# A change to a kernel

A Trainium2 kernel in Tile. Each change is traced through the code before it is run; then its result is given, and at the end why.

## The inputs

From the reference program:

~~~python
kernel_name = 'mk_recurrent_d4_jaxref_r8_87f695'
~~~

The reference program's inputs, by name, type and shape:

~~~text
L0_attn_x: float32 [4, 1024, 128]
L0_attn_W_in: float32 [384, 128]
L0_attn_W_zxbcdt: float32 [772, 128]
L0_attn_conv_w: float32 [512, 4]
L0_attn_conv_b: float32 [512]
L0_attn_dt_bias: float32 [4]
L0_attn_A_log: float32 [4]
L0_attn_D_param: float32 [4]
L0_attn_norm_pre_w: float32 [128]
L0_attn_norm_gated_w: float32 [256]
L0_attn_W_out: float32 [128, 256]
L0_ffn_w_gate: float32 [352, 128]
L0_ffn_w_up: float32 [352, 128]
L0_ffn_w_down: float32 [128, 352]
L1_attn_Wq: float32 [8, 8]
L1_attn_bq: float32 [8]
L1_attn_Wk: float32 [8, 8]
L1_attn_bk: float32 [8]
L1_attn_Wv: float32 [8, 8]
L1_attn_bv: float32 [8]
L1_ffn_router_w: float32 [128, 8]
L1_ffn_w1: float32 [8, 128, 256]
L1_ffn_w3: float32 [8, 128, 256]
L1_ffn_w2: float32 [8, 256, 128]
L2_attn_rms_w: float32 [128]
L2_attn_in_proj_w: float32 [128, 800]
L2_attn_in_proj_b: float32 [800]
L2_attn_conv_w: float32 [256, 4]
L2_attn_conv_b: float32 [256]
L2_attn_gate_w: float32 [256, 112]
L2_attn_gate_b: float32 [112]
L2_attn_log_dt_scale: float32 [16]
L2_attn_Q_w: float32 [256, 256]
L2_attn_readout_w: float32 [32, 256]
L2_attn_out_w: float32 [256, 128]
L2_attn_gn_w: float32 [256]
L2_attn_gn_b: float32 [256]
L2_attn_D_param: float32 [256]
L2_ffn_gate_w: float32 [8, 128]
L2_ffn_expert_bias: float32 [8]
L2_ffn_w_up: float32 [8, 176, 128]
L2_ffn_w_down: float32 [8, 128, 176]
L2_ffn_shared_w_up: float32 [176, 128]
L2_ffn_shared_w_down: float32 [128, 176]
L3_attn_Wq: float32 [128, 128]
L3_attn_Wk: float32 [128, 128]
L3_attn_Wv: float32 [128, 128]
L3_attn_Wp: float32 [128, 128]
L3_attn_bp: float32 [128]
L3_attn_rel_embed: float32 [256, 128]
L3_ffn_w_gate: int32 [384, 128]
L3_ffn_w_up: int32 [384, 128]
L3_ffn_w_down: int32 [128, 384]
~~~

## The kernel

This version passes the check below. Parts that the changes do not touch are left out, as marked.

~~~python
from contextlib import ExitStack
import numpy as np
import concourse.bass as bass
import concourse.tile as tile
from concourse import mybir
from concourse._compat import with_exitstack
F32 = mybir.dt.float32
BF16 = mybir.dt.bfloat16
I32 = mybir.dt.int32
AF = mybir.ActivationFunctionType
ALU = mybir.AluOpType
AX = mybir.AxisListType
PSUM = bass.MemoryType.PSUM
DRAM = bass.MemoryType.DRAM
P = 128
NB = 4
T = 1024
NT = 8
D = 128
def _constants():
    i = np.arange(P)
    row, col = i[:, None], i[None, :]
    parts = []
    def rows(a):
        a = np.asarray(a, np.float32)
        return np.ascontiguousarray(np.broadcast_to(a.reshape(1, -1), (P, a.size)))
    parts.append(("ident", np.eye(P)))
    parts.append(("tri", row <= col))
    parts.append(("neg_ssd", np.where(col >= row, 0.0, -1e30)))
    parts.append(("tril", col < row))
# ... lines 31 to 39 stand in the diff
    ang = (np.arange(T, dtype=np.float32)[:, None] * inv_freq[None, :]).astype(np.float32)
    tile_major = lambda a: a.reshape(NT, P, 4).transpose(1, 0, 2).reshape(P, NT * 4)
    parts.append(("cos", tile_major(np.cos(ang))))
    parts.append(("sin", tile_major(np.sin(ang))))
    parts.append(("kinv", rows(1.0 / np.arange(1, 17))))
    parts.append(("kidx", rows(np.arange(1, 17))))
    parts.append(("before", rows(np.tril(np.ones((8, 8)), -1))))
    parts.append(("freqs", rows(np.float32(1.0) / np.power(np.float32(10000.0), np.arange(16, dtype=np.float32) / np.float32(16.0)))))
    pick = np.zeros((P, 8, P))
    for e in range(8):
        pick[e, e, :] = 1.0
    parts.append(("pick", pick.reshape(P, -1)))
    at, where = 0, {}
    for name, a in parts:
        where[name] = (at, a.shape[1])
        at += a.shape[1]
    return np.concatenate([np.asarray(a, np.float32) for _, a in parts], axis=1), where
CONST, CONST_AT = _constants()
def weave(*parts):
    at = [[0.0, n, gen, 1.0 / steps] for n, (gen, steps) in enumerate(parts)]
    while at:
        first = min(at)
        if next(first[2], at) is at:
            at.remove(first)
        first[0] += first[3]
def drain(gen):
    for _ in gen:
        pass
class Kit:
    def __init__(self, tc, const_sb):
# ... lines 70 to 72 left out
        self.ident = self.c("ident")
    def c(self, name):
        at, n = CONST_AT[name]
        return self.const_sb[:, at : at + n]
    def copy(self, out, in_):
        self.n_copy += 1
        if self.n_copy % 2:
            self.nc.vector.tensor_copy(out, in_)
        else:
            self.nc.scalar.copy(out, in_)
    def transpose_tiles(self, ps, tag, sources, dst, evac=None):
        for at in range(0, len(sources), 4):
            group = sources[at : at + 4]
            pt = ps.tile([P, 4, P], F32, tag=tag, name="pt")
            for n, src in enumerate(group):
                self.nc.tensor.transpose(pt[:, n, :], src, self.ident)
            (evac or self.copy)(
                dst[:, at * P : (at + len(group)) * P],
                pt[:, : len(group), :].rearrange("p n c -> p (n c)"),
            )
    def layernorm(self, pool, x, out, eps, n_tiles=NT):
        nc = self.nc
        st = pool.tile([P, n_tiles, 6], F32, tag="ln_st", name="ln_st")
        mv = pool.tile([P, n_tiles, 2], F32, tag="ln_mv", name="ln_mv")
        rs = pool.tile([P, n_tiles], F32, tag="ln_rs", name="ln_rs")
        for t in range(n_tiles):
            nc.vector.bn_stats(st[:, t, :], x[:, t, :])
            nc.vector.bn_aggr(mv[:, t, :], st[:, t, :])
        nc.scalar.activation(rs, mv[:, :, 1], AF.Sqrt, bias=eps)
        nc.vector.reciprocal(rs, rs)
        off = pool.tile([P, n_tiles], F32, tag="ln_off", name="ln_off")
        nc.vector.scalar_tensor_tensor(off, mv[:, :, 0], -1.0, rs, op0=ALU.mult, op1=ALU.mult)
        for t in range(n_tiles):
            nc.scalar.activation(out[:, t, :], x[:, t, :], AF.Identity, bias=off[:, t : t + 1], scale=rs[:, t : t + 1])
# ... lines 107 to 111 left out
        nc.scalar.activation(e, e, AF.Exp, scale=-1.0)
        nc.scalar.activation(e, e, AF.Ln, bias=1.0)
        nc.vector.scalar_tensor_tensor(out, x, 0.0, e, op0=ALU.max, op1=ALU.add)
    def fp4(self, pool, x, out, n_blocks, rows=P, tag=""):
# ... lines 116 to 118 left out
        wide = lambda a: a.unsqueeze(2).to_broadcast([rows, n_blocks, 16])
        amax, scale, rs = small("amax"), small("scale"), small("rs")
# ... lines 121 to 127 left out
        sign = b
# ... lines 129 to 138 left out
        half = amax
# ... lines 140 to 142 left out
    def top2(self, pool, score, n_tiles, tag):
# ... lines 144 to 148 left out
        before = self.c("before").rearrange("p (e j) -> p e j", j=8)
# ... lines 150 to 153 left out
        flat = lambda a: a.rearrange("p t e j -> p t (e j)")
        wide = self.c("before").unsqueeze(1).to_broadcast([P, n_tiles, 64])
# ... lines 156 to 158 left out
        two = pool.tile([P, n_tiles, 8], F32, tag=tag + "_two", name="two")
        nc.vector.tensor_scalar(two, rank, 2.0, None, op0=ALU.is_lt)
        return two
    def update(self, x, s, g):
        self.nc.gpsimd.tensor_tensor(s, s, g, ALU.mult)
        self.nc.gpsimd.tensor_tensor(x, x, s, ALU.add)
# ... lines 165 to 170 left out
    nc, W = k.nc, {}
# ... lines 172 to 188 left out
        W[name] = w.tile([P, 4], F32, tag=name, name=name)
        bcast_row(nc, nc.sync, W[name], I[src])
    for name, src in (("fg", "L0_ffn_w_gate"), ("fu", "L0_ffn_w_up")):
        W[name] = raw.tile([P, 3, D], F32, tag=name, name=name)
# ... lines 193 to 197 left out
def prepare0(k, w, W, ps):
# ... lines 199 to 201 left out
    k.transpose_tiles(ps, "tr", [W["win"]], W["winT"])
    W["zdtT"] = w.tile([P, 260], F32, tag="zdtT", name="zdtT")
    W["xbcT"] = w.tile([P, 512], F32, tag="xbcT", name="xbcT")
    k.transpose_tiles(ps, "tr", [W["wzx"][:, c, :] for c in (0, 1)], W["zdtT"], one_scale)
    k.transpose_tiles(ps, "tr", [W["wzx"][:, c, :] for c in (2, 3, 4, 5)], W["xbcT"], one_scale)
    pt = ps.tile([P, 512], F32, tag="tr", name="pt")
# ... lines 208 to 217 left out
    with k.tc.tile_pool(name="q0", bufs=1) as qp:
        for name in ("fg", "fu"):
            W[name + "T"] = w.tile([P, 352], F32, tag=name + "T", name=name + "T")
# ... lines 221 to 224 left out
            drain(k.fp4(qp, third, third, 8, rows=96, tag="s"))
            pt = ps.tile([P, 512], F32, tag="tr", name="pt")
# ... lines 227 to 233 left out
        pt = ps.tile([P, 512], F32, tag="tr", name="pt")
# ... lines 235 to 238 left out
HT = NT // 2
def layer0(k, W, x_all, eps5, ps):
    nc, tc = k.nc, k.tc
    with tc.tile_pool(name="l0c", bufs=1) as keep, tc.tile_pool(name="l0", bufs=2) as p1, tc.tile_pool(name="l0d", bufs=2) as p2:
# ... lines 243 to 246 left out
        units = [(half, b) for half in range(2) for b in range(NB)]
# ... lines 248 to 250 left out
            xn = p2.tile([P, HT, D], F32, tag="xn", name="xn")
# ... lines 252 to 258 left out
        now = start(*units[0])
        drain(upto(now[3]))
# ... lines 261 to 270 left out
    xnT = p1.tile([P, HT * P], F32, tag="xnT", name="xnT")
    k.transpose_tiles(ps, "tr", [xn[:, t, :] for t in range(HT)], xnT)
# ... lines 273 to 280 left out
    wide = lambda name: k.c(name)[:, 16 * half : 16 * half + 16].rearrange("p (t f) -> p t f", f=4).unsqueeze(2).to_broadcast([P, 4, 16, 4])
# ... lines 282 to 294 left out
    nc.scalar.activation(ss, ss, AF.Sqrt, bias=eps5, scale=1.0 / D)
# ... lines 296 to 300 left out
    k.transpose_tiles(ps, "tr", [hq[:, t, :] for t in range(HT)], hT)
# ... lines 302 to 318 left out
        xp = p2.tile([P, 3 + HT * P], F32, tag="xp", name="xp")
# ... lines 320 to 337 left out
        pt = ps.tile([P, 4, P], F32, tag="tr", name="pt")
# ... lines 339 to 357 left out
    wide = lambda a: a.unsqueeze(2).to_broadcast([P, 16, 64])
# ... lines 359 to 361 left out
        heads = xs[:, t, :].rearrange("p (h d) -> p h d", d=64)
# ... lines 363 to 367 left out
        at = slice(c * P, (c + 1) * P)
        pr = ps.tile([P, 4, P], F32, tag="mm", name="pr")
# ... lines 370 to 380 left out
        py = ps.tile([P, 512], F32, tag="mm", name="py")
# ... lines 382 to 417 left out
    nc.scalar.activation(ss2, ss2, AF.Sqrt, bias=eps5, scale=1.0 / 256)
# ... lines 419 to 421 left out
        k.transpose_tiles(ps, "tr", [sz[:, t, 0:P], sz[:, t, P:256]], yT.rearrange("p c n -> p (c n)"))
        po = ps.tile([P, 512], F32, tag="o", name="po")
# ... lines 424 to 435 left out
        k.transpose_tiles(ps, "tr", [xq[:, 0, :], xq[:, 1, :]], xqT)
# ... lines 437 to 447 left out
        yield from k.fp4(p2, blocks(hm), blocks(hm), 44, tag="h")
        yield
        po = ps.tile([P, 4, D], F32, tag="o", name="po")
        for t in range(2):
            pt = ps.tile([P, 4, P], F32, tag="tr", name="pt")
# ... lines 453 to 464 left out
    nc, W = k.nc, {}
# ... lines 466 to 468 left out
    W["bias"] = w.tile([P, 3, 16, 8], F32, tag="bias1", name="bias1")
# ... lines 470 to 495 left out
def layer1(k, W, x_all, eps5, ps):
    nc, tc = k.nc, k.tc
    with tc.tile_pool(name="l1", bufs=1) as p1, tc.tile_pool(name="l1d", bufs=2) as p2:
# ... lines 499 to 501 left out
        units = [(half, b) for half in range(2) for b in range(NB)]
# ... lines 503 to 505 left out
            xn = p2.tile([P, HT, D], F32, tag="xn", name="xn")
            k.layernorm(p2, x, xn, eps5, HT)
            xnT = p2.tile([P, HT * P], F32, tag="xnT", name="xnT")
            k.transpose_tiles(ps, "tr", [xn[:, t, :] for t in range(HT)], xnT)
# ... lines 510 to 514 left out
                k.transpose_tiles(ps, "tr", [masked], maskedT)
# ... lines 516 to 520 left out
        now = start(*units[0])
        drain(upto(now[3]))
# ... lines 523 to 558 left out
def heads1(k, W, p1, p2, ps, xnT, maskedT, s, keep):
    nc = k.nc
    R = 4 * 16
# ... lines 562 to 570 left out
        heads = lambda n: qkv[:, t, n, :].rearrange("p (h d) -> p h d", d=8)
# ... lines 572 to 578 left out
    rows = lambda a: a.rearrange("p (r n) -> p r n", n=16)
    wide = lambda a: a.unsqueeze(2).to_broadcast([P, R, 16])
    srt = yield from sort16(k, p2, scf, R)
    new = lambda name: p2.tile([P, R * 16], F32, tag=name, name=name)
# ... lines 583 to 623 left out
def moe1(k, W, p1, p2, ps, xnT, g):
# ... lines 625 to 630 left out
    two = k.top2(p2, logit, HT, "m1")
# ... lines 632 to 641 left out
    for e in range(8):
# ... lines 643 to 652 left out
        po = ps.tile([P, 4, D], F32, tag="o", name="po")
# ... lines 654 to 663 left out
def load2(k, w, raw, I):
    nc, W = k.nc, {}
    a = lambda name: I["L2_attn_" + name]
    f = lambda name: I["L2_ffn_" + name]
    def new(name, shape, src, dtype=F32):
        W[name] = w.tile(shape, dtype, tag=name, name=name)
        nc.sync.dma_start(out=W[name], in_=src)
# ... lines 671 to 676 left out
    new("qw", [P, 2, 256], a("Q_w").rearrange("(c p) n -> p c n", p=P))
    new("outw", [P, 2, D], a("out_w").rearrange("(c p) n -> p c n", p=P))
    new("cw", [P, 2, 4], a("conv_w").rearrange("(c p) k -> p c k", p=P))
    W["ro"] = w.tile([P, 256], F32, tag="ro", name="ro")
    for b in range(NB):
# ... lines 682 to 685 left out
        W[name] = w.tile([P, n], F32, tag=name, name=name)
        col_load(nc, nc.sync, W[name], a(src))
    for name, src, n in (("vb", a("in_proj_b")[768:800], 32), ("gb", a("gate_b"), 112), ("ldt", a("log_dt_scale"), 16)):
        W[name] = w.tile([P, n], F32, tag=name, name=name)
# ... lines 690 to 699 left out
def prepare2(k, w, W, ps):
    nc = k.nc
    W["upT"] = w.tile([P, 8 * 176], BF16, tag="upT", name="upT")
# ... lines 703 to 705 left out
    W["gateT"] = w.tile([P, 8], F32, tag="gateT", name="gateT")
    up, dn, sup = W["up"], W["dn"], W["sup"]
    k.transpose_tiles(ps, "tr", [up[:, c, :] for c in range(11)], W["upT"])
    for e in range(9):
        pt = ps.tile([P, 2, P], F32, tag="tr", name="pt")
        nc.tensor.transpose(pt[:, 0, :], dn[:, e, 0:128], k.ident)
        nc.tensor.transpose(pt[0:48, 1, :], dn[:, e, 128:176], k.ident)
        dst = W["dnT"][:, e] if e < 8 else W["sdnT"]
        k.copy(dst[:, 0, :], pt[:, 0, :])
        k.copy(dst[0:48, 1, :], pt[0:48, 1, :])
    pt = ps.tile([P, 184], F32, tag="tr", name="pt")
    nc.tensor.transpose(pt[:, 0:128], sup[:, 0, :], k.ident)
    nc.tensor.transpose(pt[:, 128:176], sup[0:48, 1, :], k.ident[0:48, 0:48])
    nc.tensor.transpose(pt[:, 176:184], W["gate8"], k.ident[0:8, 0:8])
    k.copy(W["supT"], pt[:, 0:176])
    k.copy(W["gateT"], pt[:, 176:184])
    W["outd"] = w.tile([P, 2, D], F32, tag="outd", name="outd")
# ... lines 723 to 729 stand in the diff
        wide = lambda name: dram.tile([P, NB * NT, D], F32, tag=name, name=name)
        xd, rd, gd = wide("xd"), wide("rd"), wide("gd")
        szd = dram.tile([P, 2, NB * T], F32, tag="szd", name="szd")
        kd = dram.tile([256, NB * T], F32, tag="kd", name="kd")
        qd = dram.tile([256, NB * T], F32, tag="qd", name="qd")
        small = lambda name, shape=(P, 512): keep.tile(list(shape), F32, tag=name, name=name)
        cosp, sinp, outg = small("cosp"), small("sinp"), small("outg")
        coef = {name: small(name) for name in ("bias0", "bias1", "scale", "decay")}
        o = small("o", (P, T))
        late = ExitStack()
        with tc.tile_pool(name="l2g", bufs=1, side="right") as gp:
            raw = {
                "V": gp.tile([P, 32, 32], F32, tag="V", name="V"),
                "G": gp.tile([P, 7, 32, 16], F32, tag="G", name="G"),
                "N": gp.tile([P, 2, 32, 16], F32, tag="N", name="N"),
            }
            with tc.tile_pool(name="l2p", bufs=1) as p1, tc.tile_pool(name="l2pd", bufs=2) as p2:
                xn = p1.tile([P, NB * NT, D], F32, tag="xn", name="xn")
                for b in range(NB):
                    k.layernorm(p2, x_all[:, tokens(b), :], xn[:, tokens(b), :], eps5)
                    nc.sync.dma_start(out=xd[:, tokens(b), :], in_=xn[:, tokens(b), :])
                project2(k, W, p1, p2, ps, xn, rd, szd, kd, qd, raw)
            f1 = late.enter_context(tc.tile_pool(name="l2f", bufs=1))
            f2 = late.enter_context(tc.tile_pool(name="l2fd", bufs=2))
            experts = experts2(k, W, f1, f2, ps, xd, gd)
            with tc.tile_pool(name="l2m", bufs=1) as mp:
                gates2(k, W, mp, ps, raw, cosp, sinp, outg, coef, experts)
        with late, tc.tile_pool(name="l2s1", bufs=1) as p1, tc.tile_pool(name="l2s", bufs=2) as p2, \
                tc.tile_pool(name="l2sd", bufs=2, space=DRAM) as dram2:
            scan2(k, p1, p2, ps, dram2, kd, qd, coef, o, experts)
        with tc.tile_pool(name="l2o", bufs=2) as p2:
            retT = p2.tile([P, T], F32, tag="retT", name="retT")
            retrieve2(k, p2, ps, o, cosp, sinp, outg, retT)
            for b in range(NB):
                sz = p2.tile([P, 2, T], F32, tag="szb", name="szb")
                nc.sync.dma_start(out=sz, in_=szd[:, :, b * T : (b + 1) * T])
                g = p2.tile([P, NT, D], F32, tag="g", name="g")
                nc.sync.dma_start(out=g, in_=gd[:, tokens(b), :])
                resid = p2.tile([P, NT, D], F32, tag="resid", name="resid")
# ... lines 769 to 774 stand in the diff
        if b < NB:
            xn = p1.tile([P, NT, D], F32, tag="xn", name="xn")
            nc.scalar.dma_start(out=xn, in_=xd[:, b * NT : (b + 1) * NT, :])
            return xn
    xn = load(0)
    for b in range(NB):
        xnT = p1.tile([P, T], F32, tag="xnT", name="xnT")
        k.transpose_tiles(ps, "tr", [xn[:, t, :] for t in range(NT)], xnT)
        xn = load(b + 1)
        yield
        g = p1.tile([P, NT, D], F32, tag="g", name="g")
        yield from moe2(k, W, p1, p2, ps, xnT, g)
        nc.scalar.dma_start(out=gd[:, b * NT : (b + 1) * NT, :], in_=g)
def moe2(k, W, p1, p2, ps, xnT, g):
    nc = k.nc
    pl = ps.tile([P, 64], F32, tag="o", name="pl")
    for t in range(NT):
        nc.tensor.matmul(pl[:, 8 * t : 8 * t + 8], xnT[:, t * P : (t + 1) * P], W["gateT"], start=True, stop=True)
# ... lines 793 to 795 left out
    nc.vector.tensor_tensor(biased, score, W["ebias"].unsqueeze(1).to_broadcast([P, NT, 8]), ALU.add)
    two = k.top2(p1, biased, NT, "m2")
    nc.vector.tensor_tensor(score, score, two, ALU.mult)
    yield
    for half in range(2):
        tok = slice(half * 512, (half + 1) * 512)
        pt = ps.tile([P, 4, P], F32, tag="tr", name="pt")
        for t in range(4):
            nc.tensor.transpose(pt[0:8, t, :], score[:, 4 * half + t, :], k.ident)
        sT = p2.tile([8, 512], F32, tag="sT", name="sT")
        k.copy(sT, pt[0:8].rearrange("p n c -> p (n c)"))
        yield
        h = p1.tile([P, 8, 2, 512], BF16, tag="h", name="h")
        def weighted(e):
# ... lines 810 to 812 left out
            nc.vector.tensor_tensor(xin, xnT[:, tok], pb, ALU.mult)
            return xin
        ahead = weighted(0)
        for e in range(8):
            yield
            xin, ahead = ahead, weighted(e + 1) if e < 7 else None
            for c, n in ((0, 128), (1, 48)):
                ph = ps.tile([P, 512], F32, tag="mm", name="ph")
                first = e * 176 + c * 128
                nc.tensor.matmul(ph[0:n], W["upT"][:, first : first + n], xin, start=True, stop=True)
# ... lines 823 to 832 left out
        po = ps.tile([P, 4, D], F32, tag="o", name="po")
# ... lines 834 to 842 left out
def project2(k, W, p1, p2, ps, xn, rd, szd, kd, qd, raw):
# ... lines 844 to 852 left out
    for b in range(NB):
        xg = p1.tile([P, 2, 3 + T], F32, tag="xg", name="xg")
        nc.vector.memset(xg[:, :, 0:3], 0.0)
        for half in range(2):
            tok = slice(b * T + half * 512, b * T + half * 512 + 512)
# ... lines 858 to 862 left out
            k.transpose_tiles(ps, "tr", [xr[:, n, :] for n in range(4)], xrT, weigh)
# ... lines 864 to 868 left out
            kk = p2.tile([P, 2, 512], F32, tag="kk", name="kk")
# ... lines 870 to 872 left out
            for c in range(2):
                at = 3 + half * 512
# ... lines 875 to 895 left out
            for n, t in enumerate(tiles):
                part = slice(n * P, (n + 1) * P)
                at = n * 8 + half * 4 + b
                pv = ps.tile([P, 304], F32, tag="o", name="pv")
# ... lines 900 to 919 left out
    new = lambda name: mp.tile([P, 512], F32, tag=name, name=name)
    G = [raw["G"][:, n].rearrange("p t h -> p (t h)") for n in range(7)]
    heads = lambda a: a.rearrange("p (t h) -> p t h", h=16)
# ... lines 923 to 943 left out
    nc.scalar.activation(det, ah, AF.Square, bias=1.0)
# ... lines 945 to 972 left out
    k.transpose_tiles(ps, "tr", block(c), pc)
    next(beside, None)
    k.transpose_tiles(ps, "tr", block(s), psn)
# ... lines 976 to 1001 left out
    k.transpose_tiles(ps, "tr", block(qc), cosp)
    next(beside, None)
    k.transpose_tiles(ps, "tr", block(qs), sinp)
# ... lines 1005 to 1032 left out
        k.transpose_tiles(ps, "tr", block(src), coef[name])
CH = 8
# ... lines 1035 to 1042 left out
    new = lambda name, shape: p1.tile(shape, F32, tag=name, name=name)
# ... lines 1044 to 1051 left out
    gp.tensor_tensor(pre, pre, coef["scale"], ALU.mult)
# ... lines 1053 to 1055 left out
        first = v if n == 0 else gp
# ... lines 1057 to 1070 left out
        gp.tensor_tensor(F, F, coef["scale"][:, cols].unsqueeze(1).to_broadcast([P, CH - 1, P]), ALU.mult)
# ... lines 1072 to 1105 left out
def scan2(k, p1, p2, ps, dram, kd, qd, coef, o, beside):
    nc = k.nc
    v = nc.vector
    whole = p1.tile([P, 512 // CH], F32, tag="whole", name="whole")
# ... lines 1110 to 1124 left out
    st = ps.tile([P, 512], F32, tag="st", name="st")
    S = st[:, 256:273]
    v.memset(S[:, 0:16], 0.0)
    v.memset(S[:, 16:17], 1.0)
    last = None
    def states(i, w):
        nonlocal last
        at = slice(i * P, (i + 1) * P)
        kt, qt = p2.tile([P, 16, P], F32, tag="kt", name="kt"), p1.tile([P, 16, P], F32, tag="qt", name="qt")
        for dst, src in ((kt, kd), (qt, qd)):
# ... lines 1135 to 1150 left out
            more = p2.tile([P, 16], F32, tag="first", name="first")
# ... lines 1152 to 1154 left out
        flat = lambda a: a.rearrange("p d t -> p (d t)")
        v.tensor_tensor_scan(flat(hist), flat(mz), flat(hist), 0.0, ALU.mult, ALU.add)
        last = p2.tile([P, 16], F32, tag="last", name="last")
# ... lines 1158 to 1161 left out
    before = None
    for i in range(NT):
# ... lines 1164 to 1166 left out
        for c in range(NC):
            if c % (NC // 2) == 0:
                part = slice(c * CH, c * CH + P // 2)
                ktc, kdc = p2.tile([P, 17, P // 2], F32, tag="ktc", name="ktc"), p2.tile([P, 16, P // 2], F32, tag="kdc", name="kdc")
                for s in range(2):
                    row = slice(64 * s, 64 * s + 64)
# ... lines 1173 to 1192 left out
        before = states(i, w)
        next(before)
    for _ in range(3):
        next(before, None)
    for _ in beside:
        pass
def retrieve2(k, p2, ps, o, cosp, sinp, outg, retT):
    nc = k.nc
    O = p2.tile([P, 8, 2, 64], F32, tag="O", name="O")
    k.transpose_tiles(ps, "tr", [o[:, (n % 2 * 4 + n // 2) * P :][:, 0:P] for n in range(NT)], O.rearrange("p a s c -> p (a s c)"))
    wide = lambda a: a.rearrange("p (a c) -> p a c", c=64)
# ... lines 1204 to 1212 left out
    tiles = [ret[:, 2 * tt4 + half].rearrange("p c s -> p (c s)") for half in range(2) for tt4 in range(4)]
    k.transpose_tiles(ps, "tr", tiles, retT)
def out2(k, W, p2, ps, b, retT, sz, resid, eps5):
    nc = k.nc
    y = p2.tile([P, 2, T], F32, tag="y", name="y")
    st = p2.tile([P, 2, 2, 6], F32, tag="st", name="st")
    mv = p2.tile([P, 2, 2], F32, tag="mv", name="mv")
    rows = slice(32 * b, 32 * b + 32)
    for c in range(2):
        for half in range(2):
            tok = slice(half * 512, (half + 1) * 512)
# ... lines 1224 to 1230 left out
    flat = p2.tile([P, 4], F32, tag="flat", name="flat")
# ... lines 1232 to 1238 left out
    scale = p2.tile([P, 2], F32, tag="scale", name="scale")
    shift = p2.tile([P, 2], F32, tag="shift", name="shift")
    nc.scalar.activation(scale, pm[:, 2:4], AF.Sqrt, bias=eps5)
    nc.vector.reciprocal(scale, scale)
    nc.vector.tensor_tensor(scale, scale, W["gnw"], ALU.mult)
    nc.vector.tensor_tensor(shift, scale, pm[:, 0:2], ALU.mult)
    nc.vector.tensor_tensor(shift, W["gnb"], shift, ALU.subtract)
    for c in range(2):
        nc.vector.tensor_scalar(y[:, c, :], y[:, c, :], scale[:, c : c + 1], shift[:, c : c + 1], op0=ALU.mult, op1=ALU.add)
        nc.gpsimd.tensor_tensor(y[:, c, :], y[:, c, :], sz[:, c, :], ALU.mult)
    for half in range(2):
        po = ps.tile([P, 4, D], F32, tag="o", name="po")
        for t in range(4):
            at = (4 * half + t) * P
            for c in range(2):
                nc.tensor.matmul(po[:, t, :], y[:, c, at : at + P], W["outw"][:, c, :], start=(c == 0), stop=(c == 1))
        r = resid[:, 4 * half : 4 * half + 4, :]
        nc.vector.tensor_tensor(r, r, po, ALU.add)
INV3 = 1.0 / 8 ** 0.5
def load3(k, w, I):
    nc, W = k.nc, {}
    for name in ("Wq", "Wk", "Wv", "Wp"):
# ... lines 1261 to 1264 left out
    W["rel"] = w.tile([P, 2, D], F32, tag="rel", name="rel")
    nc.sync.dma_start(out=W["rel"], in_=I["L3_attn_rel_embed"].rearrange("(c p) d -> p c d", p=P))
# ... lines 1267 to 1273 left out
    return a.rearrange("p (i j r) -> p i j r", j=4, r=32)[:, :, :, 0:8]
def heads_of(a):
    return a.rearrange("p (i j d) -> p i j d", j=4, d=8)
def prepare3(k, w, W, ps):
    nc = k.nc
    new = lambda name, shape: w.tile(shape, F32, tag=name, name=name)
    for name in ("Wq", "Wk"):
        W[name + "T"] = new(name + "T", [P, 512])
        nc.vector.memset(W[name + "T"], 0.0)
        pt = ps.tile([P, P], F32, tag="tr", name="pt")
# ... lines 1284 to 1292 stand in the diff
    with k.tc.tile_pool(name="pad3", bufs=1) as rp:
        pad = rp.tile([P, 2, 512], F32, tag="pad", name="pad")
        nc.vector.memset(pad, 0.0)
        for c in range(2):
            for i in range(4):
                nc.gpsimd.tensor_copy(spread(pad[:, c, :])[:, i], heads_of(W["rel"][:, c, :])[:, i])
        for i in range(4):
            k.transpose_tiles(ps, "tr", [pad[:, c, i * P : (i + 1) * P] for c in (0, 1)], W["emb"][:, i, :])
        e0 = rp.tile([P, 4], F32, tag="e0", name="e0")
        nc.vector.tensor_copy(e0, W["emb"][:, :, 0])
        for i in range(4):
            nc.vector.tensor_scalar(W["emb"][:, i, :], W["emb"][:, i, :], e0[:, i : i + 1], None, op0=ALU.subtract)
        nc.vector.tensor_scalar(W["emb"][:, :, 0], e0, -1.0, None, op0=ALU.mult)
        for name in ("gate", "up", "down"):
            f = rp.tile([P, 3, D], F32, tag="f" + name, name="f" + name)
# ... lines 1308 to 1438 stand in the diff
    low = [p2.tile([P, 3], F32, tag=f"low{j}", name="low") for j in range(4)]
    least = [3e38] * 4
    plain = max(0, t - 4) * P
    for first in range(0, n, 512):
        last = min(first + 512, n)
# ... lines 1444 to 1450 stand in the diff
            if first < plain:
                nc.vector.tensor_scalar(
                    neg[:, 0:plain], sc[:, j, 0:plain], -INV3, None, op0=ALU.mult, op1=ALU.min, accum_out=m[:, 0:1]
                )
                least[j] = m[:, 0:1]
            begin = max(first, plain)
            slot = 4 - t + begin // P
# ... lines 1458 to 1497 stand in the diff
            tag: stack.enter_context(tc.tile_pool(name=f"{name}_{tag}", bufs=n, space=PSUM)) for tag, n in bufs.items()
        }
    def tile(self, shape, dtype, tag, name):
        return self.pools[tag].tile(shape, dtype, tag=tag, name=name)
@with_exitstack
def tile_kernel(ctx: ExitStack, tc: tile.TileContext, I, out):
    nc = tc.nc
    const = ctx.enter_context(tc.tile_pool(name="const", bufs=1))
    n_const = CONST_AT["pick"][0]
    const_sb = const.tile([P, n_const], F32, tag="const_sb", name="const_sb")
    nc.sync.dma_start(out=const_sb, in_=I["const"][:, 0:n_const])
# ... lines 1509 to 1515 stand in the diff
        ps = PsumTags(st, tc, {"mm": 4, "tr": 2, "o": 2}, "ps0")
        with tc.tile_pool(name="raw0", bufs=1) as raw0:
            W = load0(k, w0, raw0, I)
            src = I["L0_attn_x"].rearrange("b (t p) d -> p b t d", p=P)
            for b in range(NB):
                nc.sync.dma_start(out=x_all[:, b * NT : (b + 1) * NT, :], in_=src[:, b])
            W1 = load1(k, w1, I)
            prepare0(k, w0, W, ps)
        layer0(k, W, x_all, eps5, ps)
    with tc.tile_pool(name="w2", bufs=1) as w2:
        with tc.tile_pool(name="raw2", bufs=1) as raw2:
            W2 = load2(k, w2, raw2, I)
            with ExitStack() as st:
                ps = PsumTags(st, tc, {"mm": 4, "tr": 2, "o": 2}, "ps1")
                prepare1(k, w1, W1, ps)
                layer1(k, W1, x_all, eps5, ps)
            right.close()
            st2 = ExitStack()
# ... lines 1534 to 1547 stand in the diff
    nc = bacc.Bacc("TRN2", target_bir_lowering=False, num_devices=1)
    arrays, I = {}, {}
    for name, a in list(inputs.items()) + [("const", CONST)]:
        a = np.ascontiguousarray(a)
        arrays[f"in_{name}"] = a
        I[name] = nc.dram_tensor(f"in_{name}", a.shape, mybir.dt.from_np(a.dtype), kind="ExternalInput").ap()
    out = nc.dram_tensor("out_0", (NB, T, D), F32, kind="ExternalOutput").ap()
    with tile.TileContext(nc) as tc:
        tile_kernel(tc, I, out)
    r = run_bass_kernel_spmd(nc, [arrays], core_ids=[0])
    return r.results[0]["out_0"]
~~~

## The check

Each version is built for the chip and then run in the instruction-level simulator with its race detector on. The run must end, and the outputs must be finite and agree with the reference within bounds. A version can fail by a data race, a semaphore race, a deadlock, NaN or inf, wrong values, a read of memory that it has not written, or a refusal by the build. The simulator fills memory that was never written with NaN and refuses most reads of bytes that still belong to an earlier tile. Tile gives a tile its slot at its first write; tiles of one tag take their slots in the order in which the code first writes them, while other ready work may be reordered; a deadlock over slots is found when the kernel is built.

## Change 1, to the kernel above

~~~diff
--- before.py
+++ after.py
@@ -31,9 +31,9 @@
     parts.append(("bd8", np.kron(np.eye(16), np.ones((8, 8)))))
     parts.append(("bd16", np.kron(np.eye(8), np.full((16, 16), 1.0 / 16.0))))
     parts.append(("ones", np.ones((P, P))))
-    parts.append(("neg_causal", np.where(col > row, -1e9 * np.sqrt(8.0), 0.0)))
-    parts.append(("upper", col > row))
-    parts.append(("offdiag", col != row))
+    parts.append(("sel3", (row // 32 == col // 8 % 4) & (row // 8 % 4 == col // 32)))
+    parts.append(("of_a", (row // 8 % 4) == np.arange(4)[None, :]))
+    parts.append(("of_t", (row % 8) == np.arange(8)[None, :]))
     parts.append(("sel16", (row // 16) == np.arange(8)[None, :]))
     parts.append(("rep8", np.where(row < 8, (col % 8) == row, 0.0)))
     inv_freq = (np.float32(1.0) / np.power(np.float32(10000.0), np.arange(0, 8, 2, dtype=np.float32) / np.float32(8.0))).astype(np.float32)
@@ -723,7 +723,7 @@
     for c in range(2):
         nc.vector.tensor_scalar(W["outd"][:, c, :], W["outw"][:, c, :], W["dpar"][:, c : c + 1], None, op0=ALU.mult)
     nc.scalar.activation(W["ldt"], W["ldt"], AF.Exp)
-def layer2(k, W, x_all, eps5, ps):
+def layer2(k, W, x_all, eps5, ps, x3):
     nc, tc = k.nc, k.tc
     tokens = lambda b: slice(b * NT, (b + 1) * NT)
     with tc.tile_pool(name="l2", bufs=1) as keep, tc.tile_pool(name="l2dram", bufs=1, space=DRAM) as dram:
@@ -769,6 +769,7 @@
                 nc.sync.dma_start(out=resid, in_=rd[:, tokens(b), :])
                 out2(k, W, p2, ps, b, retT, sz, resid, eps5)
                 k.update(x_all[:, tokens(b), :], resid, g)
+                nc.sync.dma_start(out=x3[:, tokens(b), :], in_=x_all[:, tokens(b), :])
 def experts2(k, W, p1, p2, ps, xd, gd):
     nc = k.nc
     def load(b):
@@ -1284,9 +1285,18 @@
         nc.tensor.transpose(pt, W[name], k.ident)
         for i in range(4):
             k.copy(spread(W[name + "T"])[:, i], heads_of(pt)[:, i])
-    for name in ("Wv", "Wp"):
-        W[name + "T"] = new(name + "T", [P, D])
-        k.transpose_tiles(ps, "tr", [W[name]], W[name + "T"])
+    W["WvT"] = new("WvT", [P, D])
+    k.transpose_tiles(ps, "tr", [W["Wv"]], W["WvT"])
+    W["WpB"] = new("WpB", [P, 4, 4, D])
+    with k.tc.tile_pool(name="wide3", bufs=1) as rp:
+        wide = rp.tile([P, 4, 4, 4, 8], F32, tag="wide", name="wide")
+        for a in range(4):
+            nc.gpsimd.tensor_copy(wide[:, :, :, a, :], W["Wp"].rearrange("p (i j d) -> p i j d", j=4, d=8))
+        for i in range(4):
+            pt = ps.tile([P, P], F32, tag="tr", name="pt")
+            nc.tensor.transpose(pt, wide[:, i].rearrange("p j a d -> p (j a d)"), k.ident)
+            for a in range(4):
+                nc.vector.tensor_scalar(W["WpB"][:, i, a, :], pt, k.c("of_a")[:, a : a + 1], None, op0=ALU.mult)
     W["bpw"] = new("bpw", [P, D])
     nc.gpsimd.tensor_copy(W["bpw"], W["bp"])
     W["emb"] = new("emb", [P, 4, 256])
@@ -1308,131 +1318,153 @@
             nc.vector.tensor_scalar(f, W[name], 1.0 / 127.0, None, op0=ALU.mult)
             W[name + "T"] = new(name + "T", [P, 3, D])
             k.transpose_tiles(ps, "tr", [f[:, c, :] for c in range(3)], W[name + "T"].rearrange("p c d -> p (c d)"))
-VW = 9
-def layer3(k, W, x_all, out, eps5, ps):
+def layer3(k, W, x3, out, eps5, ps):
     nc, tc = k.nc, k.tc
-    dst = out.rearrange("b (t p) d -> p b t d", p=P)
     with ExitStack() as st:
         pool = lambda name, bufs, **kw: st.enter_context(tc.tile_pool(name=name, bufs=bufs, **kw))
-        p1, p2, dram = pool("l3", 1), pool("l3d", 2), pool("rel3", 2, space=DRAM)
-        deep = {"S": pool("l3s", 8), "prob": pool("l3p", 4)}
-        v9 = p1.tile([P, NT, 16 * VW + 23], F32, tag="v9", name="v9")
-        nc.vector.memset(v9, 0.0)
-        nc.vector.memset(v9[:, :, 0 : 16 * VW].rearrange("p t (h d) -> p t h d", d=VW)[:, :, :, 8:9], 1.0)
-        for b in range(NB):
-            x = x_all[:, b * NT : (b + 1) * NT, :]
-            xn = p1.tile([P, NT, D], F32, tag="xn", name="xn")
-            k.layernorm(p2, x, xn, eps5)
-            xnT = p1.tile([P, T], F32, tag="xnT", name="xnT")
-            k.transpose_tiles(ps, "tr", [xn[:, t, :] for t in range(NT)], xnT)
-            g = p1.tile([P, NT, D], F32, tag="g", name="g")
-            ffn3(k, W, p1, ps, xnT, g)
-            s = p1.tile([P, NT, D], F32, tag="s", name="s")
-            attention3(k, W, p1, p2, deep, ps, dram, xnT, v9, s)
-            k.update(x, s, g)
-            nc.sync.dma_start(out=dst[:, b], in_=x)
-def ffn3(k, W, p1, ps, xnT, g):
-    nc = k.nc
-    h = p1.tile([P, 4, T], F32, tag="k", name="h")
-    for c in range(3):
-        pgu = ps.tile([P, 2, 2, 512], F32, tag="sc", name="pgu")
-        for n, name in enumerate(("gateT", "upT")):
-            for half in range(2):
-                tok = slice(half * 512, (half + 1) * 512)
-                nc.tensor.matmul(pgu[:, n, half, :], W[name][:, c, :], xnT[:, tok], start=True, stop=True)
-        flat = lambda n: pgu[:, n].rearrange("p a c -> p (a c)")
-        nc.scalar.activation(h[:, c, :], flat(0), AF.Silu)
-        nc.vector.tensor_tensor(h[:, c, :], h[:, c, :], flat(1), ALU.mult)
+        p1, p2, dram = pool("l3", 1), pool("l3d", 2), pool("rel3", 3, space=DRAM)
+        deep = {"rel": pool("l3r", 3), "S": pool("l3s", 5), "T": pool("l3t", 5)}
+        vb = [p1.tile([P, 32, 4, 4, 8], F32, tag=f"vb{n}", name="vb") for n in range(2)]
+        for v in vb:
+            nc.gpsimd.memset(v, 0.0)
+        units = [(b, i, t) for b in range(NB) for i in range(4) for t in range(NT)]
+        batch, group, rels = {}, {}, {}
+        def begin(b):
+            batch[b] = begin3(k, W, p2, deep, ps, dram, x3, b, eps5)
+        def project(n):
+            if n < 4 * NB:
+                b, i = divmod(n, 4)
+                group[n] = project3(k, W, p2, deep, ps, batch[b], vb[n % 2], i)
+        def ahead(n):
+            if n < len(units):
+                b, i, t = units[n]
+                rels[n] = relative3(k, W, p2, deep, ps, dram, group[4 * b + i]["q"], i, t)
+        def scores(n):
+            if n < len(units):
+                b, i, t = units[n]
+                return scores3(k, p2, deep, ps, group[4 * b + i], rels[n], t)
+        begin(0)
+        project(0)
+        for n in range(3):
+            ahead(n)
+        now = scores(0)
+        weights = o = None
+        for n, (b, i, t) in enumerate(units):
+            at = 4 * b + i
+            S, now = now, scores(n + 1)
+            if t % 2 == 0:
+                weights = [deep["T"].tile([P, 2, T], F32, tag="T", name="wT") for _ in range(4)]
+            for j in range(4):
+                nc.vector.transpose(weights[j][:, t % 2, 0 : (t + 1) * P], S[j][:, 0 : (t + 1) * P])
+            if t == 0:
+                o = ps.tile([P, 8, 32], F32, tag="o", name="po")
+            if t % 2:
+                weigh3(k, weights, vb[at % 2], o, t // 2)
+            if t == 2 and i == 1 and b + 1 < NB:
+                begin(b + 1)
+            if t == 3:
+                project(at + 1)
+            if t == NT - 1:
+                if i == 0:
+                    batch[b]["on"] = p1.tile([P, 4, 256], F32, tag="on", name="on")
+                finish3(k, p2, ps, o, group[at]["sums"], batch[b]["on"][:, i, :])
+                if i == 3:
+                    end3(k, W, deep, ps, batch[b], out[b])
+            ahead(n + 3)
+def begin3(k, W, p2, deep, ps, dram, x3, b, eps5):
+    nc = k.nc
+    x = p2.tile([P, 2, 4, D], F32, tag="x", name="x")
     for half in range(2):
-        po = ps.tile([P, 4, D], F32, tag="tr", name="po")
         for t in range(4):
-            at = (4 * half + t) * P
-            for c in range(3):
-                nc.tensor.matmul(po[:, t, :], h[:, c, at : at + P], W["downT"][:, c, :], start=(c == 0), stop=(c == 2))
-        nc.scalar.activation(g[:, 4 * half : 4 * half + 4, :], po, AF.Silu)
-def attention3(k, W, p1, p2, deep, ps, dram, xnT, v9, s):
-    nc = k.nc
-    q = p1.tile([P, 4, 1 + T], F32, tag="q", name="q")
-    nc.vector.memset(q[:, :, 0:1], 0.0)
-    kk = p1.tile([P, 4, T], F32, tag="k", name="k")
-    for dst, name in ((q[:, :, 1:], "WqT"), (kk, "WkT")):
-        for ii in range(2):
-            pp = ps.tile([P, 2, T], F32, tag="sc", name="pp")
-            for i in range(2):
-                for half in range(2):
-                    tok = slice(half * 512, (half + 1) * 512)
-                    n = 2 * ii + i
-                    nc.tensor.matmul(pp[:, i, tok], W[name][:, n * P : (n + 1) * P], xnT[:, tok], start=True, stop=True)
-            nc.vector.tensor_copy(dst[:, 2 * ii, :], pp[:, 0, :])
-            nc.scalar.copy(dst[:, 2 * ii + 1, :], pp[:, 1, :])
+            at = b * NT + 4 * half + t
+            nc.sync.dma_start(out=x[32 * t : 32 * t + 32, half], in_=x3[:, at, :].rearrange("(a i) d -> i a d", i=32))
+    wide = lambda name: deep["T"].tile([P, 2, T], F32, tag="T", name=name)
+    xn = wide("xn")[:, 0, :].rearrange("p (n d) -> p n d", d=D)
+    k.layernorm(p2, x.rearrange("p h a d -> p (h a) d"), xn, eps5)
+    xnT = p2.tile([P, T], F32, tag="xnT", name="xnT")
+    for half in range(2):
+        pt = ps.tile([P, 4, P], F32, tag="tr", name="pt")
+        for a in range(4):
+            nc.tensor.transpose(pt[:, a, :], xn[:, 4 * half + a, :], k.ident)
+        dst = xnT[:, half * 512 : (half + 1) * 512].rearrange("p (t a i) -> p a t i", t=4, a=4)
+        k.copy(dst, pt.rearrange("p a (t i) -> p a t i", i=32))
     pv = ps.tile([P, 2 * NT, D], F32, tag="sc", name="pv")
     for t in range(NT):
         nc.tensor.matmul(pv[:, t, :], xnT[:, t * P : (t + 1) * P], W["WvT"], start=True, stop=True)
-    nc.vector.tensor_copy(
-        v9[:, :, 0 : 16 * VW].rearrange("p t (h d) -> p t h d", d=VW)[:, :, :, 0:8],
-        pv[:, 0:NT].rearrange("p t (h d) -> p t h d", d=8),
-    )
-    o = p1.tile([P, NT, D], F32, tag="oo", name="oo")
-    units = [(i, t) for i in range(4) for t in range(NT)]
-    rels = {}
-    def ahead(n):
-        if n < len(units) and n % 2 == 0:
-            rels[n // 2] = relative3(k, W, p2, ps, dram, q, units[n][0], units[n][1] // 2)
-    ahead(0)
-    ahead(2)
-    S = scores3(k, p2, deep, ps, q, kk, rels[0], *units[0])
-    po = None
-    for n, (i, t) in enumerate(units):
-        if n + 1 < len(units):
-            now = scores3(k, p2, deep, ps, q, kk, rels[(n + 1) // 2], *units[n + 1])
-        if t % 4 == 0:
-            po = ps.tile([P, 4, P], F32, tag="o", name="po")
-        weigh3(k, deep, ps, v9, S, po, i, t)
-        if t % 4 == 3:
-            finish3(k, p2, ps, po, o, i, t // 4)
-        ahead(n + 3)
-        S = now
-    oT = p1.tile([P, T], F32, tag="oT", name="oT")
-    k.transpose_tiles(ps, "tr", [o[:, t, :] for t in range(NT)], oT)
-    pp = ps.tile([P, 2 * NT, D], F32, tag="sc", name="pp")
-    for t in range(NT):
-        nc.tensor.matmul(pp[:, t, :], oT[:, t * P : (t + 1) * P], W["WpT"], start=True, stop=True)
-    nc.vector.tensor_tensor(s, pp[:, 0:NT], W["bpw"].unsqueeze(1).to_broadcast([P, NT, D]), ALU.add)
-def relative3(k, W, p2, ps, dram, q, i, pair):
-    nc = k.nc
-    r = p2.tile([P, 4, 2, 256], F32, tag="r", name="r")
-    for jp in range(2):
-        js = (2 * jp, 2 * jp + 1)
-        pr = [ps.tile([P, 2, 256], F32, tag="tr", name="pr") for _ in js]
-        for m in range(2):
-            for j, to in zip(js, pr):
-                at, t = slice(32 * j, 32 * j + 8), 2 * pair + m
-                nc.tensor.matmul(to[:, m, :], q[at, i, t * P : (t + 1) * P], W["emb"][at, i, :], start=True, stop=True)
-        for j, to in zip(js, pr):
-            nc.scalar.copy(r[:, j], to)
-    flat = dram.tile([8, P, 384], F32, tag="flat", name="flat")
-    rows, r8 = flat.rearrange("n p u -> p n u"), r.rearrange("p j m u -> p (j m) u")
-    nc.sync.dma_start(out=rows[:, :, 0:256], in_=r8)
-    nc.sync.dma_start(out=rows[:, :, 256:384], in_=r8[:, :, 0:P])
+    v = wide("v")[:, 0, :].rearrange("p (n d) -> p n d", d=D)
+    nc.scalar.copy(v, pv[:, 0:NT])
+    vd = dram.tile([T, D], F32, tag="vd", name="vd")
+    nc.sync.dma_start(out=vd.rearrange("(t p) d -> p t d", p=P), in_=v)
+    g = p2.tile([P, 2, 4, D], F32, tag="g", name="g")
+    for half in range(2):
+        ffn3(k, W, wide("h").rearrange("p a c -> p (a c)")[:, 0:1536], ps, xnT, g, half)
+    return {"x": x, "xnT": xnT, "vd": vd, "g": g}
+def ffn3(k, W, h, ps, xnT, g, half):
+    nc = k.nc
+    h = h.rearrange("p (c t) -> p c t", c=3)
+    tok = xnT[:, half * 512 : (half + 1) * 512].rearrange("p (t a i) -> p a t i", t=4, a=4)
+    for c in range(3):
+        pgu = ps.tile([P, 4, 512], F32, tag="sc", name="pgu")
+        for n, name in enumerate(("gateT", "upT")):
+            nc.tensor.matmul(pgu[:, n, :].rearrange("p (a t i) -> p a t i", a=4, t=4), W[name][:, c, :], tok, start=True, stop=True)
+        nc.scalar.activation(h[:, c, :], pgu[:, 0, :], AF.Silu)
+        nc.vector.tensor_tensor(h[:, c, :], h[:, c, :], pgu[:, 1, :], ALU.mult)
+    po = ps.tile([P, 4, D], F32, tag="tr", name="po")
+    for a in range(4):
+        for c in range(3):
+            nc.tensor.matmul(po[:, a, :], h[:, c, a * P : (a + 1) * P], W["downT"][:, c, :], start=(c == 0), stop=(c == 2))
+    nc.scalar.activation(g[:, half], po, AF.Silu)
+def project3(k, W, p2, deep, ps, seq, vb, i):
+    nc = k.nc
+    q = p2.tile([P, 1 + T], F32, tag="q", name="q")
+    kk = p2.tile([P, T], F32, tag="k", name="k")
+    nc.gpsimd.memset(q[:, 0:1], 0.0)
+    pp = ps.tile([P, 2, T], F32, tag="sc", name="pp")
+    for n, name in enumerate(("WqT", "WkT")):
+        for half in range(2):
+            tok = slice(half * 512, (half + 1) * 512)
+            nc.tensor.matmul(pp[:, n, tok], W[name][:, i * P : (i + 1) * P], seq["xnT"][:, tok], start=True, stop=True)
+    nc.scalar.copy(q[:, 1:], pp[:, 0, :])
+    nc.scalar.copy(kk, pp[:, 1, :])
+    v = deep["T"].tile([P, 2, T], F32, tag="T", name="vr")[:, 0, :].rearrange("p (n c) -> p n c", c=32)
+    for a in range(4):
+        rows = slice(32 * a, 32 * a + 32)
+        nc.sync.dma_start(out=v[rows], in_=seq["vd"].rearrange("(n r) d -> r n d", r=32)[:, :, 32 * i : 32 * i + 32])
+        nc.gpsimd.tensor_copy(vb[rows, :, :, a, :], v[rows].rearrange("p n (j d) -> p n j d", d=8))
+    return {"q": q, "k": kk, "sums": p2.tile([P, 4, NT], F32, tag="sums", name="sums")}
+def relative3(k, W, p2, deep, ps, dram, q, i, t):
+    nc = k.nc
+    r = p2.tile([P, 4, 256], F32, tag="r", name="r")
+    pr = [ps.tile([P, 2, 256], F32, tag="tr", name="pr") for _ in range(2)]
+    for j in range(4):
+        at = slice(32 * j, 32 * j + 8)
+        nc.tensor.matmul(pr[j % 2][:, j // 2, :], q[at, t * P : (t + 1) * P], W["emb"][at, i, :], start=True, stop=True)
+    for n in range(2):
+        nc.scalar.copy(r.rearrange("p (m n) u -> p n m u", n=2)[:, n], pr[n])
+    flat = dram.tile([4, P, 384], F32, tag="flat", name="flat")
+    rows = flat.rearrange("n p u -> p n u")
+    nc.sync.dma_start(out=rows[:, :, 0:256], in_=r)
+    nc.sync.dma_start(out=rows[:, :, 256:384], in_=r[:, :, 0:P])
     base = flat[:]
-    rel = p2.tile([P, 8, 5, P], F32, tag="rel", name="rel")
-    shear = lambda n: bass.AP(base.tensor, base.offset + P, [(383, P), (P * 384, 8), (1, n)])
+    rel = deep["rel"].tile([P, 4, 5, P], F32, tag="rel", name="rel")
+    shear = lambda n: bass.AP(base.tensor, base.offset + P, [(383, P), (P * 384, 4), (1, n)])
     nc.sync.dma_start(out=rel[:, :, 3:5, :].rearrange("p n s c -> p n (s c)"), in_=shear(256))
-    if pair:
+    if t >= 3:
         nc.sync.dma_start(out=rel[:, :, 1, :], in_=shear(P))
     def select(slot, sign, op, fill):
         nc.gpsimd.affine_select(
             out=rel[:, :, slot, :], in_=rel[:, :, 4, :], compare_op=op, fill=fill,
-            base=0, pattern=[[0, 8], [-sign, P]], channel_multiplier=sign,
+            base=0, pattern=[[0, 4], [-sign, P]], channel_multiplier=sign,
         )
-    if pair >= 1:
+    if t >= 2:
         select(2, 1, ALU.not_equal, 0.0)
-    if pair >= 2:
+    if t >= 4:
         select(0, -1, ALU.is_gt, 0.0)
     select(4, 1, ALU.is_ge, -1e9 * 8 ** 0.5)
     return rel
-def scores3(k, p2, deep, ps, q, kk, rel, i, t):
-    nc = k.nc
+def scores3(k, p2, deep, ps, group, rel, t):
+    nc = k.nc
+    q, kk = group["q"], group["k"]
     n = (t + 1) * P
     at = lambda j: slice(32 * j, 32 * j + 8)
     S = [deep["S"].tile([P, T], F32, tag="S", name="neg") for _ in range(4)]
@@ -1444,7 +1476,7 @@
         sc = ps.tile([P, 4, 512], F32, tag="sc", name="score")
         for j in range(4):
             nc.tensor.matmul(
-                sc[:, j, 0 : last - first], q[at(j), i, 1 + t * P : 1 + n], kk[at(j), i, first:last], start=True, stop=True
+                sc[:, j, 0 : last - first], q[at(j), 1 + t * P : 1 + n], kk[at(j), first:last], start=True, stop=True
             )
         for j in range(4):
             neg, m = S[j], low[j]
@@ -1458,40 +1490,54 @@
             here = m[:, 1:2] if first == 0 else m[:, 2:3]
             nc.vector.tensor_tensor_reduce(
                 out=neg[:, begin:last], in0=sc[:, j, begin - first : last - first],
-                in1=rel[:, 2 * j + t % 2, slot : slot + (last - begin) // P, :].rearrange("p s c -> p (s c)"),
+                in1=rel[:, j, slot : slot + (last - begin) // P, :].rearrange("p s c -> p (s c)"),
                 scale=-INV3, scalar=least[j], op0=ALU.add, op1=ALU.min, accum_out=here,
             )
             least[j] = here
     for j in range(4):
-        nc.gpsimd.tensor_scalar(S[j][:, 0:n], S[j][:, 0:n], -1.0, least[j], op0=ALU.mult, op1=ALU.add)
+        nc.scalar.activation(
+            S[j][:, 0:n], S[j][:, 0:n], AF.Exp, bias=least[j], scale=-1.0, accum_out=group["sums"][:, j, t : t + 1]
+        )
     return S
-def weigh3(k, deep, ps, v9, S, po, i, t):
-    nc = k.nc
-    for jb in range(t + 1):
-        pt = ps.tile([P, 4, P], F32, tag="tr", name="pt")
+def weigh3(k, weights, vb, o, pair):
+    nc = k.nc
+    both, second = range(0, 8 * pair + 4), range(8 * pair + 4, 8 * pair + 8)
+    for kb in [*both[:-1], *second, both[-1]]:
+        m = slice(1, 2) if kb in second else slice(0, 2)
         for j in range(4):
-            nc.tensor.transpose(pt[:, j, :], S[j][:, jb * P : (jb + 1) * P], k.ident)
-        prob = deep["prob"].tile([P, 4, P], F32, tag="prob", name="prob")
-        nc.scalar.activation(prob, pt, AF.Exp)
-        for j in range(4):
-            first = VW * (4 * i + j)
             nc.tensor.matmul(
-                po[32 * j : 32 * j + 32, t % 4, :], v9[:, jb, first : first + 32], prob[:, j, :], start=(jb == 0), stop=(jb == t)
+                o[32 * j : 32 * j + 32, 2 * pair + m.start : 2 * pair + 2, :], vb[:, kb, j].rearrange("p a d -> p (a d)"),
+                weights[j][:, m, 32 * kb : 32 * kb + 32], start=(kb == 0), stop=(kb == both[-1]),
             )
-def finish3(k, p2, ps, po, o, i, half):
-    nc = k.nc
-    oc = p2.tile([P, 4, P], F32, tag="oc", name="oc")
-    nc.vector.tensor_copy(oc, po)
-    pt = ps.tile([P, 4, P], F32, tag="tr", name="pt")
-    for t in range(4):
-        nc.tensor.transpose(pt[:, t, :], oc[:, t, :], k.ident)
-    heads = pt.rearrange("p t (j r) -> p t j r", r=32)
-    total = p2.tile([P, 4, 4], F32, tag="total", name="total")
-    nc.vector.reciprocal(total, heads[:, :, :, 8])
+def finish3(k, p2, ps, o, sums, on):
+    nc = k.nc
+    nc.vector.reciprocal(sums, sums)
+    turned = p2.tile([P, 32], F32, tag="turned", name="turned")
+    nc.vector.transpose(turned, sums.rearrange("p j t -> p (j t)"))
+    by_t = p2.tile([P, 8, 32], F32, tag="by_t", name="by_t")
     nc.vector.tensor_tensor(
-        o[:, 4 * half : 4 * half + 4, 32 * i : 32 * i + 32].rearrange("p t (j d) -> p t j d", d=8), heads[:, :, :, 0:8],
-        total.unsqueeze(3).to_broadcast([P, 4, 4, 8]), ALU.mult,
+        by_t, turned.unsqueeze(1).to_broadcast([P, 8, 32]), k.c("of_t").unsqueeze(2).to_broadcast([P, 8, 32]), ALU.mult
     )
+    pr = ps.tile([P, 256], F32, tag="tr", name="pr")
+    nc.tensor.matmul(pr, k.c("sel3"), by_t.rearrange("p t i -> p (t i)"), start=True, stop=True)
+    nc.scalar.copy(on, o.rearrange("p t i -> p (t i)"))
+    nc.vector.tensor_tensor(on, on, pr, ALU.mult)
+def end3(k, W, deep, ps, seq, out):
+    nc = k.nc
+    s = deep["T"].tile([P, 2, T], F32, tag="T", name="s")[:, 0, :].rearrange("p (h a d) -> p h a d", h=2, a=4)
+    for half in range(2):
+        po = ps.tile([P, 4, D], F32, tag="tr", name="po")
+        for i in range(4):
+            nc.tensor.matmul(
+                po.rearrange("p a d -> p (a d)"), seq["on"][:, i, half * P : (half + 1) * P],
+                W["WpB"][:, i].rearrange("p a d -> p (a d)"), start=(i == 0), stop=(i == 3),
+            )
+        nc.vector.tensor_tensor(s[:, half], po, W["bpw"].unsqueeze(1).to_broadcast([P, 4, D]), ALU.add)
+    k.update(seq["x"], s, seq["g"])
+    for half in range(2):
+        for t in range(4):
+            at = (4 * half + t) * P
+            nc.sync.dma_start(out=out[at : at + P].rearrange("(a i) d -> i a d", i=32), in_=seq["x"][32 * t : 32 * t + 32, half])
 class PsumTags:
     def __init__(self, stack, tc, bufs, name):
         self.pools = {
@@ -1509,7 +1555,11 @@
     k = Kit(tc, const_sb)
     eps5 = const.tile([P, 1], F32, tag="eps5", name="eps5")
     nc.vector.memset(eps5, 1e-5)
-    x_all = const.tile([P, NB * NT, D], F32, tag="x_all", name="x_all")
+    store = ctx.enter_context(tc.tile_pool(name="x3", bufs=1, space=DRAM))
+    x3 = store.tile([P, NB * NT, D], F32, tag="x3", name="x3")
+    whole = ExitStack()
+    xp = whole.enter_context(tc.tile_pool(name="x", bufs=1, side="right"))
+    x_all = xp.tile([P, NB * NT, D], F32, tag="x_all", name="x_all")
     right = ExitStack()
     w1 = right.enter_context(tc.tile_pool(name="w1", bufs=1, side="right"))
     with tc.tile_pool(name="w0", bufs=1) as w0, ExitStack() as st:
@@ -1534,14 +1584,15 @@
             ps = PsumTags(st2, tc, {"mm": 3, "tr": 2, "o": 2, "st": 1}, "ps2")
             prepare2(k, w2, W2, ps)
         with st2:
-            layer2(k, W2, x_all, eps5, ps)
+            layer2(k, W2, x_all, eps5, ps, x3)
     w3 = right.enter_context(tc.tile_pool(name="w3", bufs=1, side="right"))
     W3 = load3(k, w3, I)
-    with right, tc.tile_pool(name="t3", bufs=1) as t3, ExitStack() as st:
+    with whole, right, tc.tile_pool(name="t3", bufs=1) as t3, ExitStack() as st:
         ps = PsumTags(st, tc, {"sc": 1, "tr": 3, "o": 1}, "ps3")
         prepare3(k, t3, W3, ps)
         right.close()
-        layer3(k, W3, x_all, out, eps5, ps)
+        whole.close()
+        layer3(k, W3, x3, out, eps5, ps)
 def kernel(**inputs):
     import concourse.bacc as bacc
     from concourse.bass_utils import run_bass_kernel_spmd
~~~

### Trace

1. Hunks in order.
- Constants: `neg_causal`, `upper`, `offdiag` give way to `sel3` [128,128], `of_a` [128,4], `of_t` [128,8].
- `layer2` takes `x3` and stores each batch of `x_all` to it.
- `prepare3`: `WpT` goes; `WpB` [P,4,4,D] is built through `wide` and a "tr" transpose.
- `layer3`: units (b,i,t); pools rel 3, S 5, T 5, DRAM 3; new `begin3`, `ffn3`, `project3`, `relative3`; PSUM sc 1, tr 3, o 1.
- `scores3`: new indices; `Exp` with `accum_out` into `sums`.
- `weigh3`, `finish3`, `end3`: rewritten around `nc.vector.transpose` and `o` [P,8,32].
- `tile_kernel`: `x_all` sits in a right-side pool closed before `layer3`.

2. Do the removed constants have readers? None stands in the printed lines; left-out lines may hold one. Pool order on the right side in `tile_kernel`: x, w1 (closed), w3, then `right.close()`, `whole.close()`, last opened first closed. The weights layer 3 reads (`WqT`, `WpB`, `bpw`, `emb`, `gateT`) live in `t3`.

3. SBUF per partition. `vb` 32·4·4·8·4 B = 16 KiB × 2 = 32; `on` 4; p2 double: x 8, xnT 8, g 8, q about 8.1, k 8, r 8, by_t 2, small about 1.5, together about 52; rel 4·5·128·4 = 10 KiB × 3 = 30; S 20; T 8 KiB × 5 = 40. Sum about 178. `t3`: WqT, WkT 4, WvT 0.5, WpB 8, bpw 0.5, emb 4, three FFN 4.5 = 21.5. Constants: four [128] parts, bd8, bd16, ones, sel3, rep8 make 9·128 = 1152 columns, plus 4+8+8+64+32+64+16 = 196, total 1348·4 = 5392 B. In bytes: layer 3 pools 32768+4096+30720+20480+40960 = 129024; p2 pairs x, xnT, g, k, r 40960, q 2·4128 = 8256, by_t 2048, sums 256, turned 256, ln tiles about 704, low 256: 52736; t3 22016; const about 5440. Total about 209216 against about 208 KiB, some 3.5 KiB spare. Left-out lines could add tiles; on the printed lines it fits. PSUM: sc 8 KiB = 4 banks, tr 3, o 1: eight.

4. Tag T, five slots. `begin(0)`: xn, v, h, h, each released by readers that need no T slot. `project(0)`: `vr`, released by four Pool copies. At n=0 four `wT` are first written; they are held to `weigh3` at n=1. At t=2, i=1, four `wT` are live while `begin(b+1)` takes xn, v, h, h one after another through the fifth slot: xn frees after the transposes, v after its DMA, h after the down matmuls. None waits on `weigh3`. `end3`'s `s` comes after `weigh3` at t=7. No cycle here.

5. Tag S, five slots. `scores(n+1)` is traced before the transposes of unit n. Unit n holds four; S(n+1)[0] takes the fifth, S(n+1)[1] needs the release by the transpose of S(n)[0] on VectorE, traced later. That transpose depends on `Exp` of unit n and a T slot, not on unit n+1, so it is ready work that may go first. At even t it needs T slots freed by `weigh3` of the previous unit on TensorE, which needs only earlier work: transposes, `vb` and `o`. The single sc slot is held by unit n+1's score until its four reads; `begin3`'s `pv` and `pgu` at t=2 come after those reads, which need the transposes of unit n, whose `wT` writes precede xn in tag order. The chain resolves.

6. Tags q, k, sums, x, g (two slots), rel (three). `ahead(n+3)` follows `scores(n+1)`; live rels are n+1..n+3 at most. `ahead` reaches the next group at t=5; `project(at+1)` ran at t=3. q of group at+1 takes the slot of at−1, finished. `begin(b+1)` reuses b−1's x, released by `end3`. `on` is single and rewritten after `end3` read it. `vb[(at+1)%2]` was last read by group at−1.

7. rel coverage. slot = 4−t+begin/P. t=0: slot 4. t=1: 3..4. t=2: 2..4, slot 2 written for `t >= 2`. t=3: 1..4, slot 1 loaded for `t >= 3`. t=4: first=0 reads 0..3, first=512 slot 4. t=7: plain=384, begin 384, slot 0; then slot 1, four slots. All written. Shear maximum: 128+127·383+255 = 49024 < 49152. `pr[j % 2][:, j // 2]` maps back to j = 2m+n. Heads j=0 and j=2 write one bank from row tiles 0 and 64, with j=1 between. Is this a collision? The Trainium skill, "PSUM — Partial Sum Buffer", states that different row tiles cannot access one bank at once, that software must synchronise them, and that such writes raise an error.

8. Following that. The old code had `pr` per j: `for j, to in zip(js, pr)`, each tile written by one row tile only, both m at the same partitions `32 * j`. `scores3` likewise gives each j its own bank, `sc[:, j]` of 512 fp32. The new code writes `pr[0][:, 0]` from partitions 0..7 and `pr[0][:, 1]` from partitions 64..71; `pr[0]` is 2·256·4 = 2 KiB, one bank, all 128 partitions. `pr[1]` takes rows 32 and 96. The four matmuls are consecutive on TensorE. The Trainium skill, "TensorE: Matmul & The Clock Gate", says small-K matmuls in distinct row groups run concurrently, starts a few ns apart. j=2 has no dependency on j=0 beyond queue order: disjoint columns, same inputs `q`, `emb`, and its slot was taken at j=0. No semaphore separates them. This arises first at `ahead(0)`.

9. `weigh3` flags. pair 0: kb order 0,1,2,4..7,3. kb=0 starts columns of tiles 0 and 1 in quadrant j; 4..7 add to tile 1; kb=3 stops both. pair 1's start clears bits of finished columns only, data stay. `wT[:,0]` is written to (t+1)·128 = 32·(8·pair+4) columns, matching `both`. Operands span 128 partitions, one row tile, four column tiles.

10. Layout. The 32×32 transpose gives wT[(a,key), kb·32+query]; vb[(a,key), kb, j, a', d] is nonzero for a'=a; output partition 32j+8a+d, column (t, query). `turned`[(a', j·8+t), query]; `by_t` masks row%8 = t; `sel3` picks row//32 = a, row//8%4 = j. `WpB` rows (j,a,d) masked by `of_a`; `end3` output partitions (t,i), columns (a,d), as in `x`. `sums` [j,t] is written for all eight t before `finish3`. Values agree.

11. Weighing. Slots close, values agree, space fits by a thin margin that unseen tiles could break. The one fault on the printed lines is step 8: two row tiles writing one PSUM bank with only queue order, on every schedule, from the first `relative3`. The forecast is a PSUM bank conflict reported as a data race.

Verdict before the run: it fails with a data race (chance of passing: 30 in 100).

### Result

The version failed with a data race.

~~~text
PsumBankConflict: PSUM bank conflict (core 0): PE WRITE(pr_13305) and the earlier PE WRITE(pr_13305) both use PSUM bank 6, partitions 0-31, and nothing orders them: the earlier instruction is PE instruction #4091 and engine PE is only synchronized with PE instructions through #4090. PSUM collision: two Tensor Engine matmuls from different row tiles (stationary operands at SBUF partitions 0 and 64, tiling mode 32x128) write the same PSUM bank quadrant (partitions 0-127 and 0-127) without ordering. The PE array runs different row tiles of one tiling mode concurrently; on trn2 this is NRT error 1004 (PSUM_COLLISION) at 4 or more fp32 columns per matmul and silently wrong sums at 1-2 columns.
Prior Instruction I-13307 :  PE Matmult wait:S[Activation_49]>=1567 out=[dt.float32@pr_13305_set:[[512, 128], [1, 256]]] in=[dt.float32@emb_13071_set:[[1024, 8], [1, 256]], dt.float32@q_13284_set:[[1025, 8], [1, 128]]] start_tensor_calc=True stop_tensor_calc=True tile_size=(32, 128) tile_position=(0, 0) 
Current Instruction I-13309 :  PE Matmult out=[dt.float32@pr_13305_set+256:[[512, 128], [1, 256]]] in=[dt.float32@emb_13071_set+65536:[[1024, 8], [1, 256]], dt.float32@q_13284_set+65600:[[1025, 8], [1, 128]]] start_tensor_calc=True stop_tensor_calc=True tile_size=(32, 128) tile_position=(64, 0)  update:S[PE_49]+=3
~~~

## Trying a fix

Step 8 found it: `pr_13305` is `pr[0]` in PSUM bank 6, and I-13307 at tile_position (0, 0) and I-13309 at (64, 0) are heads j=0 and j=2. Each head needs its own "tr" tile, because no other bank is free.

~~~diff
--- before.py
+++ after.py
@@ -1436,10 +1436,9 @@
     nc = k.nc
     r = p2.tile([P, 4, 256], F32, tag="r", name="r")
-    pr = [ps.tile([P, 2, 256], F32, tag="tr", name="pr") for _ in range(2)]
     for j in range(4):
         at = slice(32 * j, 32 * j + 8)
-        nc.tensor.matmul(pr[j % 2][:, j // 2, :], q[at, t * P : (t + 1) * P], W["emb"][at, i, :], start=True, stop=True)
-    for n in range(2):
-        nc.scalar.copy(r.rearrange("p (m n) u -> p n m u", n=2)[:, n], pr[n])
+        pr = ps.tile([P, 256], F32, tag="tr", name="pr")
+        nc.tensor.matmul(pr, q[at, t * P : (t + 1) * P], W["emb"][at, i, :], start=True, stop=True)
+        nc.scalar.copy(r[:, j], pr)
     flat = dram.tile([4, P, 384], F32, tag="flat", name="flat")
     rows = flat.rearrange("n p u -> p n u")
~~~

Each `pr` now holds one row tile's output. The fourth takes a used slot of the three only after the copy on ScalarE that emptied it, which orders the two matmuls. Each copy frees its slot, so no cycle arises, and PSUM stays at eight banks. The remaining risk is a fault that the stop at the first `relative3` hid, such as the Pool writes into `vb` from differing start partitions after its memset, or a value error. A pass is more likely. Chance of passing: 75 in 100.

The patched version passed the check.

The run confirms the cause. The patch cures the fault and keeps the change; the patched version was not run on a chip. Four copies replace two, and the fourth matmul waits for a copy to free one of three "tr" slots. No other printed place needs mending, since `scores3` gives each head its own bank. The forecast's risks in `vb` and in values did not show.

## Why change 1 failed

The deciding rule is in the Trainium skill, "PSUM — Partial Sum Buffer": different row tiles may not access one bank at once, and software must order them. Before the change `for j, to in zip(js, pr)` gave each head its own tile, and both halves `to[:, m, :]` came from the same row tile. The fault would count on a chip too: the page reports error 1004 from four fp32 columns, and these matmuls write 256 (not run on a chip).

The trace in hindsight. Step 8 decided it.

Step 3 has one miscount: its "ln tiles about 704". The printed shapes give (192+64+32+32)·2 = 640 bytes, so the total is 209152 with about 3,700 spare.

Steps 2 and 3 rested on left-out lines: readers of the removed constants and unseen tiles. The failing version was built and reached the simulator, which settles both, and also the slot cycles of steps 4 to 6. That run stopped before steps 9 and 10 were tested. The patched version keeps those lines and passed, which bears out their flags, layout and values in the simulator only.

To carry over. When a change repacks small-K matmul outputs into PSUM tiles, list for each bank and 32-partition quadrant the start partition of the operands of every matmul that writes it. Two different row tiles of one tiling mode that write one bank and quadrant need separate tiles, or something that orders the two matmuls beyond queue order, such as a semaphore wait, even when their columns are disjoint.
